# A change to a kernel

A Trainium2 kernel in Tile for eight cores. Each change is traced through the code before it is run; then its result is given, and at the end why.

## The inputs

From the reference program:

~~~python
kernel_name = 'mk_adaln_d1_jaxref_r8_2eb056'
~~~

The reference program's inputs, by name, type and shape, before any split over the cores:

~~~text
L0_attn_x: bfloat16 [2, 1024, 128]
L0_attn_W_dq: bfloat16 [128, 32]
L0_attn_W_uq: bfloat16 [32, 128]
L0_attn_W_dkv: bfloat16 [128, 32]
L0_attn_W_uk: bfloat16 [32, 128]
L0_attn_W_uv: bfloat16 [32, 128]
L0_attn_W_o: bfloat16 [128, 128]
L0_ffn_Wr1: bfloat16 [128, 32]
L0_ffn_br1: bfloat16 [32]
L0_ffn_Wr2: bfloat16 [32, 8]
L0_ffn_br2: bfloat16 [8]
L0_ffn_Ws1: bfloat16 [128, 512]
L0_ffn_bs1: bfloat16 [512]
L0_ffn_Ws2: bfloat16 [512, 128]
L0_ffn_bs2: bfloat16 [128]
L0_ffn_We1: bfloat16 [8, 128, 512]
L0_ffn_be1: bfloat16 [8, 512]
L0_ffn_We2: bfloat16 [8, 512, 128]
L0_ffn_be2: bfloat16 [8, 128]
L0_c: bfloat16 [2, 128]
L0_wmod: bfloat16 [128, 768]
~~~

## The kernel

This version passes the check below.

~~~python
import concourse.bass as bass
from concourse import mybir
import ml_dtypes
import numpy as np
F32 = mybir.dt.float32
BF16 = mybir.dt.bfloat16
ALU = mybir.AluOpType
ACTF = mybir.ActivationFunctionType
AX = mybir.AxisListType
ENG = mybir.EngineType
RG = [list(range(8))]
NEG = -1.0e30
S_LEN = 1024
NT = 8
NWARM = 0
T2 = 128
ORDER = [3, 7, 6, 5, 4, 2, 1, 0]
PIECES = [[3, 5, 6, 7], [0, 1, 2, 4]]
def runs(tiles):
    r = []
    for j, t in enumerate(tiles):
        if r and r[-1][1] + r[-1][2] == t:
            r[-1][2] += 1
        else:
            r.append([j, t, 1])
    return r
def input_shard_spec():
    cols = (None, ("core_b", "hbm"))
    return {
        "L0_attn_x": ("core_a", None, None),
        "L0_c": ("core_a", None),
        "L0_attn_W_uq": cols,
        "L0_attn_W_uk": cols,
        "L0_attn_W_uv": cols,
    }
def bc(ap, shape):
    return ap.to_broadcast(shape)
def kernel(tc, ins, outs):
    nc = tc.nc
    out = outs[0][:]
    ins = {k: v[:] for k, v in ins.items()}
    pe, act, dve, pool = nc.tensor, nc.scalar, nc.vector, nc.gpsimd
    import contextlib
    with contextlib.ExitStack() as ctx:
        ctx.enter_context(tc.manual_schedule(engines={ENG.Activation, ENG.PE, ENG.DVE, ENG.SP}))
        sb = ctx.enter_context(tc.sbuf_pool(name="sb", bufs=1))
        wk = ctx.enter_context(tc.sbuf_pool(name="wk", bufs=2))
        ps_mx = ctx.enter_context(tc.psum_pool(name="ps_mx", bufs=2))
        ps_ex = ctx.enter_context(tc.psum_pool(name="ps_ex", bufs=4))
        def bank(shape, dt, name):
            return ps_ex.tile(shape, dt, name=name, tag="ex")
        x = ins["L0_attn_x"]
        xs = sb.tile([128, NT, 128], BF16, name="xs")
        xr = x[0].rearrange("(t p) c -> p t c", p=128)
        crow = sb.tile([1, 128], BF16, name="crow")
        wmod = sb.tile([128, 6, 128], BF16, name="wmod")
        wmr = ins["L0_wmod"].rearrange("k (s d) -> k s d", s=6)
        wd = sb.tile([128, 64], BF16, name="wd")
        wu = sb.tile([32, 96], BF16, name="wu")
        for i, n in enumerate(("uq", "uk", "uv")):
            nc.gpsimd.dma_start(out=wu[:, 32 * i:32 * i + 32], in_=ins["L0_attn_W_" + n])
        nc.sync.dma_start(out=crow[:], in_=ins["L0_c"])
        nc.sync.dma_start(out=xs[:, 0:4, :], in_=xr[:, 0:4, :])
        nc.sync.dma_start(out=wd[:, 0:32], in_=ins["L0_attn_W_dq"])
        nc.sync.dma_start(out=wd[:, 32:64], in_=ins["L0_attn_W_dkv"])
        nc.sync.dma_start(out=wmod[:, 0:2, :], in_=wmr[:, 0:2, :])
        nc.sync.dma_start(out=xs[:, 4:8, :], in_=xr[:, 4:8, :])
        ftab = np.zeros((8, 128, 6), dtype=np.float32)
        for r in range(8):
            ftab[r, :, r // 4] = 1.0
            ftab[r, :, 2 + r % 4] = 1.0
        fd = nc.inline_tensor(ftab, name="c_flags")
        eye = np.eye(128, dtype=np.float32)
        mq = np.where(np.tril(np.ones((128, 128))) > 0, 0.0, NEG).astype(np.float32)
        cd = nc.inline_tensor(np.concatenate([eye, mq, mq.T], axis=1).astype(ml_dtypes.bfloat16), name="c_masks")
        masks = sb.tile([128, 3, 128], BF16, name="masks")
        nc.scalar.dma_start(out=masks[:], in_=cd[:].rearrange("p (a b) -> p a b", a=3))
        identb = masks[:, 0, :]
        maskq = masks[:, 1, :]
        maskt = masks[:, 2, :]
        identf = sb.tile([128, 128], F32, name="identf")
        wmask = sb.tile([128, 896], BF16, name="wmask")
        pool.memset(wmask[:, 0:384], 0.0)
        pool.memset(wmask[:, 512:896], 0.0)
        pool.tensor_copy(wmask[:, 384:512], maskq)
        wmaskt = sb.tile([128, 896], BF16, name="wmaskt")
        pool.memset(wmaskt[:, 0:384], 0.0)
        pool.memset(wmaskt[:, 512:896], 0.0)
        pool.tensor_copy(wmaskt[:, 384:512], maskt)
        cent = sb.tile([128, 128], F32, name="cent")
        wz = sb.tile([128, 512], BF16, name="wz")
        dve.memset(wz[:], 0.0)
        dm = ps_mx.tile([128, 2, 512], F32, name="dm", tag="mx")
        qps = ps_mx.tile([128, 2, 512], F32, name="qps", tag="mx")
        def warm(n):
            for _ in range(n):
                pe.matmul(dm[:, 0, :], lhsT=wz[:, 0:128], rhs=wz[:], start=True, stop=True)
        warm(4)
        act.preload_act_table(ACTF.Exp)
        ones1 = sb.tile([1, 1], BF16, name="ones1")
        dve.memset(ones1[:], 1.0)
        mhalf = sb.tile([128, NT], F32, name="mhalf")
        pool.memset(mhalf[:], -0.5)
        econst = sb.tile([128, 8], F32, name="econst")
        pool.memset(econst[:], 2.718281828459045)
        Qc = sb.tile([128, NT, 4, 32], BF16, name="Qc")
        Kc = sb.tile([128, NT, 4, 32], BF16, name="Kc")
        Vt = sb.tile([128, NT, 4, 32], BF16, name="Vt")
        dve.memset(Qc[:, :, :, 24:32], 0.0)
        dve.memset(Kc[:, :, :, 25:32], 0.0)
        dve.memset(Kc[:, :, :, 24:25], 1.0)
        pool.memset(Vt[:, :, :, 9:32], 0.0)
        pool.memset(Vt[:, :, :, 8:9], 1.0)
        cps = bank([128, 512], F32, "cps")
        pe.matmul(cps[:, 0:1], lhsT=crow[:], rhs=ones1[:], start=True, stop=True)
        warm(2)
        th = sb.tile([128, 1], F32, name="th")
        act.activation(th[:], cps[:, 0:1], ACTF.Tanh, scale=0.5)
        scu = sb.tile([128, 1], F32, name="scu")
        dve.scalar_tensor_tensor(scu[:], th[:], 1.0, cps[:, 0:1], ALU.add, ALU.mult)
        sc = sb.tile([128, 1], F32, name="sc")
        dve.tensor_scalar(sc[:], scu[:], 0.5, None, ALU.mult)
        sch = sb.tile([128, 2], BF16, name="sch")
        dve.tensor_scalar(sch[:, 0:1], scu[:], 0.5, None, ALU.mult)
        dve.tensor_tensor(sch[:, 1:2], sc[:], sch[:, 0:1], ALU.subtract)
        xT = sb.tile([128, S_LEN], BF16, name="xT")
        qkv = sb.tile([128, NT, 96], F32, name="qkv")
        st = sb.tile([128, NT, 6], F32, name="st")
        rstd = [sb.tile([128, 4], F32, name=f"rstd{i}") for i in range(2)]
        dd = [sb.tile([128, 4], F32, name=f"dd{i}") for i in range(2)]
        d2 = [sb.tile([128, 4], F32, name=f"d2{i}") for i in range(2)]
        s2 = [sb.tile([128, 4], F32, name=f"s2{i}") for i in range(2)]
        ve = [sb.tile([128, 4], F32, name=f"ve{i}") for i in range(2)]
        KQT = sb.tile([128, 2, S_LEN], BF16, name="KQT")
        KT = KQT[:, 0, :]
        QT = KQT[:, 1, :]
        KTs = sb.tile([128, S_LEN], BF16, name="KTs")
        QTm = sb.tile([128, S_LEN], BF16, name="QTm")
        def stats_a(ts):
            for t in ts:
                dve.bn_stats(st[:, t, :], xs[:, t, :])
        def stats_b(hf):
            stats_c(hf)
            stats_d(hf)
        def stats_c(hf):
            hs = slice(4 * hf, 4 * hf + 4)
            dve.tensor_tensor(dd[hf][:], st[:, hs, 1], st[:, hs, 4], ALU.subtract)
            dve.scalar_tensor_tensor(s2[hf][:], st[:, hs, 2], 128e-5, st[:, hs, 5], ALU.add, ALU.add)
        def stats_d(hf):
            dve.scalar_tensor_tensor(d2[hf][:], dd[hf][:], 0.25, dd[hf][:], ALU.mult, ALU.mult)
            dve.scalar_tensor_tensor(ve[hf][:], s2[hf][:], 1.0 / 128, d2[hf][:], ALU.mult, ALU.add)
            pool.tensor_tensor(rstd[hf][:], ve[hf][:], mhalf[:, 0:4], ALU.pow)
        def xtrans(hf):
            cs = slice(512 * hf, 512 * hf + 512)
            xps = bank([128, 4, 128], BF16, "xps")
            for j in range(4):
                pe.transpose(xps[:, j, :], xs[:, 4 * hf + j, :], identb)
            act.copy(xT[:, cs], xps[:].rearrange("p a b -> p (a b)"))
        dve.tensor_scalar(cent[:], identb, -1.0 / 128, None, ALU.add)
        stats_a(range(0, 4))
        stats_b(0)
        wps = bank([32, 256], BF16, "wps")
        pe.transpose(wps[:, 0:128], wd[:, 0:32], identb)
        pe.transpose(wps[:, 128:256], wd[:, 32:64], identb)
        wdt = sb.tile([32, 256], BF16, name="wdt")
        act.copy(wdt[:], wps[:])
        mps = bank([128, 512], F32, "mps")
        for i, seg in enumerate((1, 0)):
            pe.matmul(mps[:, i:i + 1], lhsT=wmod[:, seg, :], rhs=sch[:, 0:1], start=True, stop=False)
            pe.matmul(mps[:, i:i + 1], lhsT=wmod[:, seg, :], rhs=sch[:, 1:2], start=False, stop=True)
        ca1 = sb.tile([128, 1], F32, name="ca1")
        act.activation(ca1[:], mps[:, 0:1], ACTF.Copy, bias=1.0)
        sa1 = sb.tile([128, 1], F32, name="sa1")
        act.copy(sa1[:], mps[:, 1:2])
        weff_ps = bank([128, 512], F32, "weff_ps")
        pe.matmul(weff_ps[:, 0:32], lhsT=wdt[:, 0:128], rhs=wu[:, 0:32], start=True, stop=True)
        pe.matmul(weff_ps[:, 32:96], lhsT=wdt[:, 128:256], rhs=wu[:, 32:96], start=True, stop=True)
        wp = sb.tile([128, 96], F32, name="wp")
        xtrans(0)
        dve.tensor_scalar(wp[:], weff_ps[:, 0:96], ca1[:], None, ALU.mult)
        weff = sb.tile([128, 96], F32, name="weff")
        w2ps = bank([128, 512], F32, "w2ps")
        pe.matmul(w2ps[:, 0:96], lhsT=cent[:], rhs=wp[:], start=True, stop=True)
        wh = sb.tile([128, 96], BF16, name="wh")
        wl = sb.tile([128, 96], BF16, name="wl")
        act.copy(wh[:], w2ps[:, 0:96])
        act.copy(weff[:], weff_ps[:, 0:96])
        stats_a(range(4, 6))
        dve.tensor_tensor(wl[:], w2ps[:, 0:96], wh[:], ALU.subtract)
        stats_a(range(6, 8))
        xtrans(1)
        cst = sb.tile([128, 96], F32, name="cst")
        q4 = [qps[:, hf, :].rearrange("p (a b) -> p a b", a=4) for hf in range(2)]
        def qkv_mm(hf):
            for j in range(4):
                t = 4 * hf + j
                pe.matmul(q4[hf][:, j, 0:96], lhsT=xT[:, 128 * t:128 * t + 128], rhs=wh[:], start=True, stop=False)
                pe.matmul(q4[hf][:, j, 0:96], lhsT=xT[:, 128 * t:128 * t + 128], rhs=wl[:], start=False, stop=True)
        def qkv_ev(hf, c):
            hs = slice(4 * hf, 4 * hf + 4)
            w = c.stop - c.start
            dve.tensor_tensor(qkv[:, hs, c], q4[hf][:, :, c], bc(rstd[hf][:].unsqueeze(2), [128, 4, w]), ALU.mult)
        qf = [sb.tile([128, 4, 32], F32, name=f"qf{hf}") for hf in range(2)]
        def heads(ap):
            return ap.rearrange("p t (h d) -> p t h d", h=4)
        def k_split(hf):
            hs = slice(4 * hf, 4 * hf + 4)
            kin = heads(qkv[:, hs, 32:64])
            dve.tensor_copy(Kc[:, hs, :, 0:8], kin)
            act.copy(Kc[:, hs, :, 16:24], kin)
            dve.tensor_tensor(Kc[:, hs, :, 8:16], kin, Kc[:, hs, :, 0:8], ALU.subtract)
        def q_split(hf, eng):
            hs = slice(4 * hf, 4 * hf + 4)
            qin = heads(qf[hf][:])
            eng.tensor_tensor(qf[hf][:], qkv[:, hs, 0:32], bc(cst[:, 0:32].unsqueeze(1), [128, 4, 32]), ALU.add)
            eng.tensor_copy(Qc[:, hs, :, 0:8], qin)
            act.copy(Qc[:, hs, :, 8:16], qin)
            eng.tensor_tensor(Qc[:, hs, :, 16:24], qin, Qc[:, hs, :, 0:8], ALU.subtract)
        def act_ev(hf, c):
            for j in range(4):
                act.activation(qkv[:, 4 * hf + j, c], q4[hf][:, j, c], ACTF.Copy, scale=rstd[hf][:, j:j + 1])
        def split_v(hf):
            hs = slice(4 * hf, 4 * hf + 4)
            vf = sb.tile([128, 4, 32], F32, name=f"vf{hf}")
            pool.tensor_tensor(vf[:], qkv[:, hs, 64:96], bc(cst[:, 64:96].unsqueeze(1), [128, 4, 32]), ALU.add)
            pool.tensor_copy(Vt[:, hs, :, 0:8], heads(vf[:]))
        def ktrans(hf, i):
            cs = slice(512 * hf, 512 * hf + 512)
            src = (Kc, Qc)[i]
            tps = bank([128, 512], BF16, "ktps")
            for j in range(4):
                pe.transpose(tps[:, 128 * j:128 * j + 128],
                             src[:, 4 * hf + j, :, :].rearrange("p h d -> p (h d)"), identb)
            if i == 0:
                act.copy(KQT[:, i, cs], tps[:])
                for p in range(2):
                    nc.sync.dma_start(out=KTs[64 * p:64 * p + 64, cs], in_=KQT[64 - 64 * p:128 - 64 * p, 0, cs])
            elif hf:
                act.copy(KQT[:, i, cs], tps[:])
            else:
                dve.tensor_copy(KQT[:, i, cs], tps[:])
        CQ, CK, CV = slice(0, 32), slice(32, 64), slice(64, 96)
        qkv_mm(0)
        cops = bank([128, 512], F32, "cops")
        pe.matmul(cops[:, 0:96], lhsT=bc(sa1[:], [128, 128]), rhs=weff[:], start=True, stop=True)
        act.copy(cst[:], cops[:, 0:96])
        stats_c(1)
        qkv_ev(0, CK)
        qkv_ev(0, CQ)
        qkv_mm(1)
        k_split(0)
        stats_d(1)
        q_split(0, dve)
        warm(2)
        ktrans(0, 0)
        ktrans(0, 1)
        act_ev(1, slice(0, 64))
        act_ev(0, CV)
        act_ev(1, CV)
        q_split(1, pool)
        dve.tensor_copy(identf[:], identb)
        w1 = sb.tile([128, 9, 512], BF16, name="w1")
        w2 = sb.tile([128, 9, 4, 128], BF16, name="w2")
        nc.sync.dma_start(out=wmod[:, 2:6, :], in_=wmr[:, 2:6, :])
        wo = sb.tile([128, 128], BF16, name="wo")
        nc.sync.dma_start(out=wo[:], in_=ins["L0_attn_W_o"])
        pid = nc.sync.partition_id()
        flags = sb.tile([128, 6], F32, name="flags")
        nc.sync.dma_start(out=flags[:], in_=fd[bass.ds(pid, 1), :, :].rearrange("o p f -> (o p) f"))
        b1 = sb.tile([128, 128], BF16, name="b1")
        b2 = sb.tile([9, 128], BF16, name="b2")
        wr1 = sb.tile([128, 32], BF16, name="wr1")
        wr2 = sb.tile([33, 8], BF16, name="wr2")
        br1r = sb.tile([1, 32], BF16, name="br1r")
        FI = sb.tile([128, 6, 128], BF16, name="FI")
        dve.memset(b1[64:96, :], 0.0)
        r1s = [sb.tile([33, T2], BF16, name=f"r1_{i}") for i in range(2)]
        Gs = [sb.tile([T2, 9], BF16, name=f"G_{i}") for i in range(2)]
        for i in range(2):
            pool.memset(r1s[i][32:33, :], 1.0)
            pool.memset(Gs[i][:, 8:9], 1.0)
        iota8 = sb.tile([128, 8], F32, name="iota8")
        pool.iota(iota8[:], pattern=[[1, 8]], base=0, channel_multiplier=0,
                  allow_small_or_imprecise_dtypes=True)
        sbT = sb.tile([128, 1], F32, name="sbT")
        cbT = sb.tile([128, 1], F32, name="cbT")
        gs = sb.tile([128, 2, 128], F32, name="gs")
        gab = sb.tile([128, 2, 128], F32, name="gab")
        wob = sb.tile([128, 128], BF16, name="wob")
        br1 = sb.tile([32, 1], F32, name="br1")
        gbt = gab[:, 1, :]
        rgb = sb.tile([128, 128], F32, name="rgb")
        def clampg(dst, src, nm, shape):
            hi = wk.tile(shape, F32, name="hi" + nm, tag="ghi")
            lo = wk.tile(shape, F32, name="lo" + nm, tag="glo")
            sg = wk.tile(shape, F32, name="sg" + nm, tag="gsg")
            pool.tensor_scalar(hi[:], src, 0.25, None, ALU.max)
            pool.tensor_scalar(lo[:], src, -0.25, None, ALU.min)
            pool.tensor_scalar(sg[:], src, 0.0, None, ALU.is_ge)
            pool.tensor_tensor(hi[:], hi[:], lo[:], ALU.subtract)
            pool.tensor_tensor(hi[:], hi[:], sg[:], ALU.mult)
            pool.tensor_tensor(dst, hi[:], lo[:], ALU.add)
        def mod():
            gaps = bank([128, 512], F32, "gaps")
            for i, seg in enumerate((2, 5)):
                o = slice(128 * i, 128 * i + 128)
                for k in range(2):
                    pe.matmul(gaps[:, o], lhsT=bc(sch[:, k:k + 1], [128, 128]), rhs=wmod[:, seg, :],
                              start=(k == 0), stop=(k == 1))
            for i, seg in enumerate((3, 4)):
                for k in range(2):
                    pe.matmul(gaps[:, 256 + i:257 + i], lhsT=wmod[:, seg, :], rhs=sch[:, k:k + 1],
                              start=(k == 0), stop=(k == 1))
            pe.matmul(gaps[0:32, 260:261], lhsT=br1r[:], rhs=ones1[:], start=True, stop=True)
            act.copy(gs[:].rearrange("p b c -> p (b c)"), gaps[:, 0:256])
            act.copy(sbT[:], gaps[:, 256:257])
            act.activation(cbT[:], gaps[:, 257:258], ACTF.Copy, bias=1.0)
            act.copy(br1[:], gaps[0:32, 260:261])
            clampg(gab[:], gs[:], "a", [128, 2, 128])
            pool.tensor_tensor(wob[:], gab[:, 0, :], wo[:], ALU.mult)
        pm = sb.tile([128, NT, 2, 4], F32, name="pm")
        def chunks(qt):
            n = 128 * (qt + 1)
            return [(0, n)] if n <= 512 else [(0, 512), (512, n)]
        class MUnit:
            def __init__(self, qt, p, a, b):
                self.qt, self.p, self.a, self.b = qt, p, a, b
                self.last = b == 128 * (qt + 1)
            def masks(self):
                self.mx = ps_mx.tile([128, 2, 512], F32, name="mx", tag="mx")
                n = self.b - self.a
                w = 512
                pe.matmul(self.mx[:, 0, 0:w], lhsT=identb, rhs=wmask[:, 512 - n:512 - n + w] if self.last else wz[:],
                          start=True, stop=False, skip_group_check=True)
                if self.last:
                    for j in (1,):
                        pe.matmul(self.mx[:, j, self.b - 128 - self.a:self.b - self.a], lhsT=identb, rhs=maskq,
                                  start=True, stop=False, skip_group_check=True)
            def scores(self):
                qt, a, b, mx = self.qt, self.a, self.b, self.mx
                h0 = 2 * self.p
                for j in range(2):
                    hp = slice(32 * (h0 + j), 32 * (h0 + j) + 32)
                    pe.matmul(mx[:, j, 0:b - a], lhsT=QT[hp, 128 * qt:128 * qt + 128], rhs=KT[hp, a:b],
                              start=not self.last and j > 0, stop=True, skip_group_check=True,
                              tile_position=(32 * (h0 + j), 0))
                if a == 0 and self.last:
                    dve.tensor_reduce(Qc[:, qt, h0:h0 + 2, 24:25], mx[:, :, 0:b], AX.X, ALU.max, negate=True)
                else:
                    dve.tensor_reduce(pm[:, qt, a // 512, h0:h0 + 2], mx[:, :, 0:b - a], AX.X, ALU.max)
                    if a:
                        dve.tensor_reduce(Qc[:, qt, h0:h0 + 2, 24:25],
                                          pm[:, qt, :, h0:h0 + 2].rearrange("p s h -> p h s"), AX.X, ALU.max,
                                          negate=True)
        def fin(qt, p):
            q0 = 128 * qt
            rows = slice(64 - 64 * p, 128 - 64 * p)
            tps = bank([128, 512], F32, "ftps")
            pe.matmul(tps[rows, 0:128], lhsT=Qc[:, qt, 2 * p:2 * p + 2, :].rearrange("p h d -> p (h d)"), rhs=identb,
                      start=True, stop=True, tile_position=(0, 64 - 64 * p))
            act.copy(QTm[rows, q0:q0 + 128], tps[rows, 0:128])
        pts = {}
        tail = [False]
        class EUnit:
            def __init__(self, qt, p, a, b):
                self.qt, self.p, self.a, self.b = qt, p, a, b
                self.ks = list(range(a // 128, b // 128))
                self.last = b == 128 * (qt + 1)
            def masks(self):
                used = self.b - self.a
                if tail[0] and self.qt != 1:
                    self.ex2 = ps_mx.tile([128, 2, 512], F32, name="ex2", tag="mx")
                    self.exs = [self.ex2[:, 0, :], self.ex2[:, 1, :]]
                else:
                    self.ex2 = None
                    self.exs = [bank([128, 512], F32, "ex") for _ in range(2)]
                self.wide = self.qt < 4
                n = used if tail[0] else 512
                if self.wide:
                    pe.matmul(self.exs[0][:, 0:n], lhsT=identb,
                              rhs=wmaskt[:, 512 - used:512 - used + n] if self.last else wz[:, 0:n],
                              start=True, stop=False, skip_group_check=True)
                elif self.last:
                    pe.matmul(self.exs[0][:, used - 128:used], lhsT=identb, rhs=maskt, start=True,
                              stop=False, skip_group_check=True)
                if self.last:
                    for j in (1,):
                        pe.matmul(self.exs[j][:, used - 128:used], lhsT=identb, rhs=maskt, start=True,
                                  stop=False, skip_group_check=True)
            def scores(self):
                q0 = 128 * self.qt
                h0 = 2 * self.p
                for i, k in enumerate(self.ks):
                    for j in range(2):
                        g = (h0 + j + 2) % 4
                        hs_ = slice(32 * g, 32 * g + 32)
                        pe.matmul(self.exs[j][:, 128 * i:128 * i + 128], lhsT=KTs[hs_, 128 * k:128 * k + 128],
                                  rhs=QTm[hs_, q0:q0 + 128], start=(i == 0 and not self.last and (j > 0 or not self.wide)), stop=True,
                                  skip_group_check=True, tile_position=(32 * g, 0))
            def exps(self):
                used = self.b - self.a
                h0 = 2 * self.p
                if self.ex2 is not None:
                    pt2 = wk.tile([128, 2, 512], BF16, name="pt2", tag="pt2", bufs=6)
                    act.activation(pt2[:, :, 0:used], self.ex2[:, :, 0:used], ACTF.Exp, scale=float(8 ** -0.5))
                    for j in range(2):
                        for i, k in enumerate(self.ks):
                            pts[self.qt, h0 + j, k] = pt2[:, j, 128 * i:128 * i + 128]
                    return
                for j in range(2):
                    pt = wk.tile([128, 512], BF16, name="pt", tag="pt", bufs=28)
                    act.activation(pt[:, 0:used], self.exs[j][:, 0:used], ACTF.Exp, scale=float(8 ** -0.5))
                    for i, k in enumerate(self.ks):
                        pts[self.qt, h0 + j, k] = pt[:, 128 * i:128 * i + 128]
        def piece_of(qt):
            for pi, tl in enumerate(PIECES):
                if qt in tl:
                    return pi, tl.index(qt)
        accs = {}
        snds = {}
        def fill(d, n):
            for _ in range(n):
                pe.matmul(d[:], lhsT=wz[:, 0:128], rhs=wz[:], start=True, stop=True)
        def pv(qt):
            abank = bank([128, 512], F32, "accT")
            accT = abank[:, 0:128]
            for k in range(qt + 1):
                for h in range(4):
                    pe.matmul(accT[32 * h:32 * h + 32, :], lhsT=Vt[:, k, h, :], rhs=pts[qt, h, k],
                              start=(k == 0), stop=(k == qt), skip_group_check=True, tile_position=(0, 32 * h))
            accs[qt] = wk.tile([128, 128], F32, name="accs", tag="accs", bufs=3)
            if tail[0]:
                dve.tensor_copy(accs[qt][:], accT)
            else:
                act.copy(accs[qt][:], accT)
        def norm(qt):
            pi, j = piece_of(qt)
            if pi not in snds:
                snds[pi] = sb.tile([128, 8, 4, 8], BF16, name=f"snd{pi}")
            nbank = bank([128, 512], F32, "nrm")
            nrm = nbank[:, 0:36]
            selr = identf[:].rearrange("p (h d) -> p h d", h=4)[:, :, 0:9]
            pe.matmul(nrm, lhsT=accs[qt][:], rhs=selr, start=True, stop=True)
            nv = nrm.rearrange("p (h d) -> p h d", h=4)
            rc = wk.tile([128, 4], F32, name="rc", tag="rc")
            dve.reciprocal(rc[:], nv[:, :, 8])
            dve.tensor_tensor(snds[pi][:, j:8:4, :, :], bc(nv[:, :, 0:8].unsqueeze(1), [128, 2, 4, 8]),
                              bc(rc[:].unsqueeze(1).unsqueeze(3), [128, 2, 4, 8]), ALU.mult)
        def norm_first(nt):
            if 1 not in snds:
                snds[1] = sb.tile([128, 8, 4, 8], BF16, name="snd1")
            nbank = bank([128, 512], F32, "nrm")
            selr = identf[:].rearrange("p (h d) -> p h d", h=4)[:, :, 0:9]
            for j in range(nt):
                pe.matmul(nbank[:, 36 * j:36 * j + 36], lhsT=accs[PIECES[1][j]][:], rhs=selr, start=True, stop=True,
                          skip_group_check=True)
            nv = nbank[:, 0:36 * nt].rearrange("p (t h d) -> p t h d", t=nt, h=4)
            rc = wk.tile([128, nt, 4], F32, name="rcf", tag="rcf")
            dve.reciprocal(rc[:], nv[:, :, :, 8])
            for g in range(2):
                dve.tensor_tensor(snds[1][:, 4 * g:4 * g + nt, :, :], nv[:, :, :, 0:8],
                                  bc(rc[:].unsqueeze(3), [128, nt, 4, 8]), ALU.mult)
        rcvs = {}
        def send(pi):
            rcv = sb.tile([128, 8, 32], BF16, name=f"rcv{pi}")
            with tc.collective(replica_groups=RG, shared_outs=[rcv[:]], sems=1) as cc:
                n = cc.remote_dma_broadcast_einops(rcv[:], snds[pi][:].rearrange("p s h d -> p s (h d)"),
                                                   remote_sem=cc.sems[0], rearrange="R p S f -> S p R f")
                cc.wait_inc(cc.sems[0], n, acquire=[rcv[:]])
            rcvs[pi] = rcv
        class Piece:
            pass
        def post_stages(pi):
            P = Piece()
            P.pi = pi
            def s0():
                atp = bank([128, T2], F32, "atp")
                for g in range(2):
                    pe.matmul(atp[:], lhsT=rcvs[pi][:, 4 * g:4 * g + 4, :].rearrange("p r f -> p (r f)"),
                              rhs=FI[:, g, :], start=(g == 0), stop=(g == 1))
                att_t = wk.tile([128, T2], BF16, name="att_t", tag="att_t")
                dve.tensor_copy(att_t[:], atp[:])
                P.att_t = att_t
            def s1():
                yps = bank([T2, 128], F32, "yps")
                for j, t in enumerate(PIECES[pi]):
                    pe.matmul(yps[:], lhsT=FI[:, 2 + j, :], rhs=xs[:, t, :], start=(j == 0), stop=False)
                pe.matmul(yps[:], lhsT=P.att_t[:], rhs=wob[:], start=False, stop=True)
                st2 = wk.tile([T2, 6], F32, name="st2", tag="st2")
                dve.bn_stats(st2[:], yps[:])
                mv = wk.tile([T2, 2], F32, name="mv", tag="mv")
                dve.bn_aggr(mv[:], st2[:])
                ve2 = wk.tile([T2, 1], F32, name="ve2", tag="ve2")
                dve.tensor_scalar(ve2[:], mv[:, 1:2], 1e-5, None, ALU.add)
                P.x1 = sb.tile([T2, 128], F32, name=f"x1_{pi}")
                act.copy(P.x1[:], yps[:])
                rs2 = wk.tile([T2, 1], F32, name="rs2", tag="rs2")
                pool.tensor_tensor(rs2[:], ve2[:], mhalf[0:T2, 0:1], ALU.pow)
                P.yps, P.mv, P.rs2 = yps, mv, rs2
            def s1b():
                yps, mv, rs2 = P.yps, P.mv, P.rs2
                xn = wk.tile([T2, 128], F32, name="xn", tag="xn")
                P.xg = sb.tile([T2, 128], F32, name=f"xg_{pi}")
                pool.tensor_tensor(P.xg[:], P.x1[:], rgb[:], ALU.mult)
                dve.tensor_scalar(xn[:], yps[:], mv[:, 0:1], rs2[:], ALU.subtract, ALU.mult)
                P.xn = xn
            def s2():
                htp = bank([128, T2], F32, "htp")
                pe.transpose(htp[:], P.xn[:], identf[0:T2, 0:T2])
                P.hT = wk.tile([128, T2], BF16, name="hT", tag="hT")
                dve.tensor_scalar(P.hT[:], htp[:], cbT[:], sbT[:], ALU.mult, ALU.add)
            def r0():
                rps = bank([32, T2], F32, "rps")
                pe.matmul(rps[:], lhsT=wr1[:], rhs=P.hT[:], start=True, stop=True)
                dve.tensor_scalar(r1s[pi][0:32, :], rps[:], br1[:], 0.0, ALU.add, ALU.max)
            def r1_():
                lps = bank([T2, 8], F32, "lps")
                pe.matmul(lps[:], lhsT=r1s[pi][:], rhs=wr2[:], start=True, stop=True)
                g8 = wk.tile([T2, 8], F32, name="g8", tag="g8")
                i8 = wk.tile([T2, 8], mybir.dt.uint32, name="i8", tag="i8")
                lg = wk.tile([T2, 8], F32, name="lg", tag="lg")
                dve.tensor_copy(lg[:], lps[:])
                dve.max_with_indices(g8[:], i8[:], lg[:])
                nb = wk.tile([T2, 1], F32, name="nb", tag="nb")
                dve.tensor_scalar(nb[:], g8[:, 0:1], -0.5, None, ALU.mult)
                P.t8 = wk.tile([T2, 8], F32, name="t8", tag="t8")
                act.activation(P.t8[:], g8[:], ACTF.Tanh, bias=nb[:], scale=0.5)
                i8f = wk.tile([T2, 2], F32, name="i8f", tag="i8f")
                dve.tensor_copy(i8f[:], i8[:, 0:2])
                oh = wk.tile([T2, 2, 8], F32, name="oh", tag="oh")
                for k in range(2):
                    dve.tensor_scalar(oh[:, k, :], iota8[0:T2, :], i8f[:, k:k + 1], 0.5, ALU.is_equal, ALU.mult)
                P.op = wk.tile([T2, 8], F32, name="op", tag="op")
                P.om = wk.tile([T2, 8], F32, name="om", tag="om")
                dve.tensor_tensor(P.op[:], oh[:, 0, :], oh[:, 1, :], ALU.add)
                dve.tensor_tensor(P.om[:], oh[:, 1, :], oh[:, 0, :], ALU.subtract)
            def r2():
                den = wk.tile([T2, 8], F32, name="den", tag="den")
                dve.tensor_scalar(den[:], P.t8[:], -1.0, 1.0, ALU.mult, ALU.add)
                rden = wk.tile([T2, 8], F32, name="rden", tag="rden")
                dve.reciprocal(rden[:], den[:])
                ge = wk.tile([T2, 8], F32, name="ge", tag="ge")
                dve.scalar_tensor_tensor(ge[:], P.t8[:], 1.0, rden[:], ALU.add, ALU.mult)
                gz = wk.tile([T2, 1], F32, name="gz", tag="gz")
                dve.reduce_sum(gz[:], ge[:], AX.X)
                gr = wk.tile([T2, 1], F32, name="gr", tag="gr")
                dve.reciprocal(gr[:], gz[:])
                gd = wk.tile([T2, 1], F32, name="gd", tag="gd")
                dve.scalar_tensor_tensor(gd[:], ge[:, 1:2], ge[:, 0:1], gr[:], ALU.subtract, ALU.mult)
                P.tw = wk.tile([T2, 1], F32, name="tw", tag="tw")
                act.activation(P.tw[:], gd[:], ACTF.Tanh, scale=0.25)
            def r3():
                P.wgt = wk.tile([T2, 8], F32, name="wgt", tag="wgt")
                dve.scalar_tensor_tensor(P.wgt[:], P.om[:], P.tw[:], P.op[:], ALU.mult, ALU.add)
                dve.tensor_copy(Gs[pi][:, 0:8], P.wgt[:])
            def r4():
                gtp = bank([9, T2], BF16, "gtp")
                pe.transpose(gtp[:], Gs[pi][:], identb[0:T2, 0:T2])
                P.GT = wk.tile([9, T2], BF16, name="GT", tag="GT")
                dve.tensor_copy(P.GT[:], gtp[:])
            return P, [s0, s1, s1b, s2, r0, r1_, r2, r3, r4]
        order = [0, 1, 2, 3, 4, 5, 6, 7, 8]
        def ffn_stages(P):
            pairs = [order[g:g + 2] for g in range(0, 9, 2)]
            hold = {}
            oph = {}
            hpss = {}
            def upb(gi):
                es = pairs[gi]
                hps = ps_mx.tile([128, 2, 512], F32, name="hps", tag="mx")
                for i, e in enumerate(es):
                    g, r = (2, 64) if e == 8 else (i, 32 * i + 4 * e)
                    gp = slice(32 * g, 32 * g + 32)
                    pe.matmul(hps[:, i, :].rearrange("p (j t) -> p j t", j=4), lhsT=b1[gp, :],
                              rhs=bc(identb[gp, r:r + 4].unsqueeze(2), [32, 4, T2]), start=True, stop=False,
                              skip_group_check=True, tile_position=(32 * g, 0))
                hpss[gi] = hps
            def up(gi):
                es = pairs[gi]
                if gi not in hpss:
                    upb(gi)
                hps = hpss[gi]
                for i, e in enumerate(es):
                    for j in range(4):
                        pe.matmul(hps[:, i, j * T2:j * T2 + T2], lhsT=w1[:, e, 128 * j:128 * j + 128], rhs=P.hT[:],
                                  start=False, stop=True, skip_group_check=True)
                a = wk.tile([128, 2, 512], BF16, name="aT", tag="aT", bufs=3)
                act.activation(a[:, 0:len(es), 0:4 * T2], hps[:, 0:len(es), 0:4 * T2], ACTF.Silu)
                hold[gi] = a
            def down(gi):
                es = pairs[gi]
                a = hold[gi]
                ops = bank([T2, 2, 128], F32, "ops")
                for i, e in enumerate(es):
                    for j in range(4):
                        pe.matmul(ops[:, i, :], lhsT=a[:, i, j * T2:j * T2 + T2], rhs=w2[:, e, j, :],
                                  start=(j == 0), stop=(j == 3 and e != 8))
                    if e == 8:
                        pe.matmul(ops[:, i, :], lhsT=P.GT[:], rhs=b2[:], start=False, stop=True)
                oph[gi] = ops
            def accum(gi):
                es = pairs[gi]
                ops = oph[gi]
                if gi == 0:
                    P.acc = sb.tile([T2, 128], F32, name=f"facc{P.pi}")
                for i, e in enumerate(es):
                    if e == 0:
                        dve.scalar_tensor_tensor(P.acc[:], ops[:, i, :], P.wgt[:, e:e + 1], P.xg[:], ALU.mult,
                                                 ALU.add)
                    elif e == 8:
                        P.osh = ops[:, i, :]
                    else:
                        dve.scalar_tensor_tensor(P.acc[:], ops[:, i, :], P.wgt[:, e:e + 1], P.acc[:], ALU.mult,
                                                 ALU.add)
            def done():
                pi = P.pi
                dve.tensor_tensor(P.acc[:], P.osh, P.acc[:], ALU.add)
                o = sb.tile([T2, 128], BF16, name=f"o{pi}")
                dve.tensor_tensor(o[:], P.acc[:], gbt, ALU.mult)
                og = sb.tile([T2, 8, 128], BF16, name=f"og{pi}")
                with tc.collective(replica_groups=RG, shared_outs=[og[:]], sems=1) as cc:
                    n = cc.remote_dma_broadcast_einops(og[:], o[:], remote_sem=cc.sems[0], repeat="R p f -> S p R f")
                    cc.wait_inc(cc.sems[0], n, acquire=[og[:]])
                for j, t0, n in runs(PIECES[pi]):
                    for b in range(2):
                        nc.sync.dma_start(
                            out=out[b, 128 * t0:128 * t0 + 128 * n, :].rearrange("(r p) c -> p r c", p=128),
                            in_=og[:, 4 * b + j:4 * b + j + n, :])
            return ([lambda gi=gi: up(gi) for gi in range(5)], [lambda gi=gi: down(gi) for gi in range(5)],
                    [lambda gi=gi: accum(gi) for gi in range(5)], [lambda gi=gi: upb(gi) for gi in range(5)], done)
        mlist = []
        for qt in ORDER:
            us = [MUnit(qt, p, a, b) for p in range(2) for a, b in chunks(qt)]
            mlist.extend([[u] for u in us] if qt > 1 else [us])
        ready, fins, todo = [], [], []
        left = {qt: 2 * len(chunks(qt)) for qt in ORDER}
        done_q = []
        cur = [0]
        PA, sA = post_stages(0)
        PB, sB = post_stages(1)
        def norm_q(qt):
            norm(qt)
            done_q.append(qt)
            for pi, tl in enumerate(PIECES):
                if qt in tl and all(t in done_q for t in tl):
                    send(pi)
        def flush_fins(i):
            while fins and fins[0][0] <= i:
                _, qt, p = fins.pop(0)
                fin(qt, p)
                ready.extend(EUnit(qt, p, a, b) for a, b in chunks(qt))
        def slot(i, mus):
            cur[0] = i
            if not mus:
                tail[0] = True
                flush_fins(i)
            eus = [ready.pop(0)] if ready else []
            if eus and ready and eus[0].qt <= 1 and tail[0]:
                eus.append(ready.pop(0))
            for mu in mus:
                mu.masks()
            for eu in eus:
                eu.masks()
            for mu in mus:
                mu.scores()
            for eu in eus:
                eu.scores()
            flush_fins(i - 2)
            for mu in mus:
                if mu.last:
                    fins.append((i, mu.qt, mu.p))
            for eu in eus:
                eu.exps()
            due = [f for d, f in todo if d <= i]
            todo[:] = [(d, f) for d, f in todo if d > i]
            for f in due:
                f()
            for qt in {eu.qt: 0 for eu in eus}:
                left[qt] -= sum(eu.qt == qt for eu in eus)
                if left[qt] == 0:
                    todo.append((i + 1, lambda qt=qt: pv(qt)))
                    todo.append((i + 2, lambda qt=qt: norm_q(qt)))
        def load_weights():
            nc.sync.dma_start(out=b1[0:32, :], in_=ins["L0_ffn_be1"].rearrange("e (j i) -> (e j) i", i=128))
            nc.sync.dma_start(out=b1[32:64, :], in_=ins["L0_ffn_be1"].rearrange("e (j i) -> (e j) i", i=128))
            nc.sync.dma_start(out=b1[64:68, :], in_=ins["L0_ffn_bs1"].rearrange("(j i) -> j i", i=128))
            nc.sync.dma_start(out=b2[0:8, :], in_=ins["L0_ffn_be2"])
            nc.sync.dma_start(out=b2[8:9, :], in_=ins["L0_ffn_bs2"].unsqueeze(0))
            nc.sync.dma_start(out=wr1[:], in_=ins["L0_ffn_Wr1"])
            nc.sync.dma_start(out=wr2[0:32, :], in_=ins["L0_ffn_Wr2"])
            nc.sync.dma_start(out=wr2[32:33, :], in_=ins["L0_ffn_br2"].unsqueeze(0))
            nc.sync.dma_start(out=br1r[:], in_=ins["L0_ffn_br1"].unsqueeze(0))
            nc.sync.dma_start(out=w1[:, 8, :], in_=ins["L0_ffn_Ws1"])
            nc.sync.dma_start(out=w2[:, 8, :, :], in_=ins["L0_ffn_Ws2"].rearrange("(j p) c -> p j c", p=128))
            for e0 in (0, 4):
                nc.sync.dma_start(out=w1[:, e0:e0 + 4, :], in_=ins["L0_ffn_We1"][e0:e0 + 4].rearrange("e c i -> c e i"))
                for e in range(e0, e0 + 4):
                    nc.sync.dma_start(out=w2[:, e, :, :],
                                      in_=ins["L0_ffn_We2"][e].rearrange("(j p) c -> p j c", p=128))
        def half_a():
            k_split(1)
            fill(bank([128, 512], F32, "dmx"), 4)
        def half_b():
            ktrans(1, 1)
            ktrans(1, 0)
            split_v(0)
            split_v(1)
            for i in range(6):
                pool.tensor_scalar(FI[:, i, :], identb, flags[:, i:i + 1], None, ALU.mult)
            load_weights()
        for i, mu in enumerate(mlist):
            slot(i, mu)
            if i == 0:
                half_a()
            if i == 1:
                fin(*fins.pop(0)[1:])
                ready.extend(EUnit(3, 0, a, b) for a, b in chunks(3))
                half_b()
            if i == 12:
                mod()
            if i == 16:
                dve.reciprocal(rgb[:], gbt)
        tail[0] = True
        late = [f for f in fins if f[1] <= 1]
        fins[:] = [f for f in fins if f[1] > 1]
        assert len(late) == 4
        flush_fins(len(mlist))
        def eu_all(eu):
            eu.masks()
            eu.scores()
            eu.exps()
        el = {qt: [e for e in ready if e.qt == qt] for qt in ORDER}
        uA, dA, cA, bA, finA = ffn_stages(PA)
        uB, dB, cB, bB, finB = ffn_stages(PB)
        a0, a1, a1b, a2, ar0, ar1, ar2, ar3, ar4 = sA
        b0, b1_, b1b, b2_, br0, br1_, br2, br3, br4 = sB
        def fin01():
            tps = bank([128, 512], F32, "ftps")
            for qt in range(2):
                for r in range(2):
                    rows = slice(64 - 64 * r, 128 - 64 * r)
                    pe.matmul(tps[rows, 128 * qt:128 * qt + 128],
                              lhsT=Qc[:, qt, 2 * r:2 * r + 2, :].rearrange("p h d -> p (h d)"), rhs=identb,
                              start=True, stop=True, tile_position=(0, 64 - 64 * r), skip_group_check=True)
            dve.tensor_copy(QTm[:, 0:256], tps[:, 0:256])
            for _, qt, p in late:
                el[qt].extend(EUnit(qt, p, a, b) for a, b in chunks(qt))
        def E(qt):
            for e in el[qt]:
                eu_all(e)
        def filler(n):
            d = bank([128, 512], F32, "fill")
            fill(d, n)
        lead = [f for _, f in todo] if not el[4] else [lambda: pv(4), lambda: norm_q(4)]
        seq = [lambda: E(4), lambda: E(2), fin01, a0, lambda: E(1), lambda: E(0),
               lambda: act.preload_act_table(ACTF.Silu), lead[0], a1, lambda: pv(2), lambda: filler(3), lead[1],
               lambda: pv(1), lambda: pv(0), a1b, lambda: filler(3), bA[0], a2, lambda: norm_first(3), lambda: send(1),
               ar0, uA[0], ar1, uA[1], ar2, dA[0], b0, ar3, cA[0], uA[2], b1_, dA[1], cA[1], uA[3], ar4, b1b, dA[2],
               cA[2], uA[4], b2_, br0, dA[3], cA[3], uB[0], br1_, dA[4], br2, cA[4], uB[1], br3, finA, dB[0], cB[0],
               uB[2], br4, dB[1], cB[1], uB[3], dB[2], cB[2], uB[4], dB[3], cB[3], dB[4], cB[4], finB]
        for f in seq:
            f()
~~~

## The check

Each version is built for the chip and then run in the instruction-level simulator with its race detector on. The run must end, and the outputs must be finite and agree with the reference within bounds. A version can fail by a data race, a semaphore race, a deadlock, NaN or inf, wrong values, a read of memory that it has not written, or a refusal by the build. The simulator fills memory that was never written with NaN and refuses most reads of bytes that still belong to an earlier tile. Tile gives a tile its slot at its first write; tiles of one tag take their slots in the order in which the code first writes them, while other ready work may be reordered; a deadlock over slots is found when the kernel is built.

## Change 1, to the kernel above

~~~diff
--- before.py
+++ after.py
@@ -14,8 +14,8 @@
 NT = 8
 NWARM = 0
 T2 = 128
-ORDER = [3, 7, 6, 5, 4, 2, 1, 0]
-PIECES = [[3, 5, 6, 7], [0, 1, 2, 4]]
+ORDER = [3, 2, 1, 0, 7, 6, 5, 4]
+PIECES = [[0, 1, 2, 3], [4, 5, 6, 7]]
 def runs(tiles):
     r = []
     for j, t in enumerate(tiles):
@@ -368,14 +368,14 @@
                 self.last = b == 128 * (qt + 1)
             def masks(self):
                 used = self.b - self.a
-                if tail[0] and self.qt != 1:
+                if tail[0]:
                     self.ex2 = ps_mx.tile([128, 2, 512], F32, name="ex2", tag="mx")
                     self.exs = [self.ex2[:, 0, :], self.ex2[:, 1, :]]
                 else:
                     self.ex2 = None
                     self.exs = [bank([128, 512], F32, "ex") for _ in range(2)]
-                self.wide = self.qt < 4
-                n = used if tail[0] else 512
+                self.wide = self.qt < 4 or tail[0]
+                n = 512
                 if self.wide:
                     pe.matmul(self.exs[0][:, 0:n], lhsT=identb,
                               rhs=wmaskt[:, 512 - used:512 - used + n] if self.last else wz[:, 0:n],
@@ -655,7 +655,7 @@
                 tail[0] = True
                 flush_fins(i)
             eus = [ready.pop(0)] if ready else []
-            if eus and ready and eus[0].qt <= 1 and tail[0]:
+            if eus and ready and eus[0].b - eus[0].a + ready[0].b - ready[0].a <= 640:
                 eus.append(ready.pop(0))
             for mu in mus:
                 mu.masks()
@@ -665,11 +665,13 @@
                 mu.scores()
             for eu in eus:
                 eu.scores()
+            if len(eus) == 2:
+                eus[0].exps()
             flush_fins(i - 2)
             for mu in mus:
                 if mu.last:
                     fins.append((i, mu.qt, mu.p))
-            for eu in eus:
+            for eu in eus[-1:]:
                 eu.exps()
             due = [f for d, f in todo if d <= i]
             todo[:] = [(d, f) for d, f in todo if d > i]
@@ -708,6 +710,11 @@
             for i in range(6):
                 pool.tensor_scalar(FI[:, i, :], identb, flags[:, i:i + 1], None, ALU.mult)
             load_weights()
+        a0, a1, a1b, a2, ar0, ar1, ar2, ar3, ar4 = sA
+        b0, b1_, b1b, b2_, br0, br1_, br2, br3, br4 = sB
+        nm = len(mlist)
+        for k, f in enumerate((a0, a1, a1b, a2)):
+            todo.append((nm - 5 + k, f))
         for i, mu in enumerate(mlist):
             slot(i, mu)
             if i == 0:
@@ -716,46 +723,27 @@
                 fin(*fins.pop(0)[1:])
                 ready.extend(EUnit(3, 0, a, b) for a, b in chunks(3))
                 half_b()
-            if i == 12:
+            if i == nm - 10:
                 mod()
-            if i == 16:
+            if i == nm - 8:
                 dve.reciprocal(rgb[:], gbt)
         tail[0] = True
-        late = [f for f in fins if f[1] <= 1]
-        fins[:] = [f for f in fins if f[1] > 1]
-        assert len(late) == 4
-        flush_fins(len(mlist))
+        flush_fins(nm)
         def eu_all(eu):
             eu.masks()
             eu.scores()
             eu.exps()
-        el = {qt: [e for e in ready if e.qt == qt] for qt in ORDER}
         uA, dA, cA, bA, finA = ffn_stages(PA)
         uB, dB, cB, bB, finB = ffn_stages(PB)
-        a0, a1, a1b, a2, ar0, ar1, ar2, ar3, ar4 = sA
-        b0, b1_, b1b, b2_, br0, br1_, br2, br3, br4 = sB
-        def fin01():
-            tps = bank([128, 512], F32, "ftps")
-            for qt in range(2):
-                for r in range(2):
-                    rows = slice(64 - 64 * r, 128 - 64 * r)
-                    pe.matmul(tps[rows, 128 * qt:128 * qt + 128],
-                              lhsT=Qc[:, qt, 2 * r:2 * r + 2, :].rearrange("p h d -> p (h d)"), rhs=identb,
-                              start=True, stop=True, tile_position=(0, 64 - 64 * r), skip_group_check=True)
-            dve.tensor_copy(QTm[:, 0:256], tps[:, 0:256])
-            for _, qt, p in late:
-                el[qt].extend(EUnit(qt, p, a, b) for a, b in chunks(qt))
-        def E(qt):
-            for e in el[qt]:
-                eu_all(e)
         def filler(n):
             d = bank([128, 512], F32, "fill")
             fill(d, n)
-        lead = [f for _, f in todo] if not el[4] else [lambda: pv(4), lambda: norm_q(4)]
-        seq = [lambda: E(4), lambda: E(2), fin01, a0, lambda: E(1), lambda: E(0),
-               lambda: act.preload_act_table(ACTF.Silu), lead[0], a1, lambda: pv(2), lambda: filler(3), lead[1],
-               lambda: pv(1), lambda: pv(0), a1b, lambda: filler(3), bA[0], a2, lambda: norm_first(3), lambda: send(1),
-               ar0, uA[0], ar1, uA[1], ar2, dA[0], b0, ar3, cA[0], uA[2], b1_, dA[1], cA[1], uA[3], ar4, b1b, dA[2],
+        print("tail", [(e.qt, e.p, e.a) for e in ready], len(todo), done_q)
+        early = [f for qt in ORDER[:-1] if any(e.qt == qt for e in ready)
+                 for f in (lambda qt=qt: pv(qt), lambda qt=qt: norm_q(qt))]
+        seq = [*[lambda e=e: eu_all(e) for e in ready], *[f for _, f in todo], *early,
+               lambda: act.preload_act_table(ACTF.Silu), bA[0], lambda: pv(4), ar0, uA[0], lambda: norm_q(4), ar1,
+               uA[1], ar2, dA[0], b0, ar3, cA[0], uA[2], b1_, dA[1], cA[1], uA[3], ar4, b1b, dA[2],
                cA[2], uA[4], b2_, br0, dA[3], cA[3], uB[0], br1_, dA[4], br2, cA[4], uB[1], br3, finA, dB[0], cB[0],
                uB[2], br4, dB[1], cB[1], uB[3], dB[2], cB[2], uB[4], dB[3], cB[3], dB[4], cB[4], finB]
         for f in seq:
~~~

### Trace

1. The diff, in order.
- `ORDER` becomes [3,2,1,0,7,6,5,4] and `PIECES` becomes [[0..3],[4..7]]. This touches the slot schedule, `snds`, `rcvs`, the residual tiles in `s1` and the output runs.
- `EUnit.masks`: in the tail every unit takes `ex2` (tag mx); `wide` is true in the tail; `n = 512`.
- `slot`: two E units are paired if their widths sum to at most 640. With two, `eus[0].exps()` moves ahead of `flush_fins`. Touches tag ex (4 banks).
- a0, a1, a1b, a2 enter `todo` at nm-5 onward; `mod()` moves to nm-10 and `rgb` to nm-8.
- `late`, `fin01`, `E`, `lead`, `norm_first(3)` and two `filler` calls leave; `seq` starts with the remaining units, `todo` and `early`.

2. Length of `mlist`. Tiles 3 and 2 give 2 entries each, tiles 1 and 0 one entry of two units each, and 7, 6, 5, 4 give 4 each (two chunks, two p). nm = 22, so `mod` runs at 12, `rgb` at 14, and a0..a2 at 17..20.

3. First trips by hand.
- Slots 0, 1: M(3,p0), M(3,p1). After slot 1, `fin(3,0)` runs and E(3,0) is ready.
- Slot 2: E(3,0). Slot 3: no E unit, `eus[-1:]` is empty; `flush_fins(1)` gives E(3,1).
- Slot 4: E(3,1), fin(2,0). Slot 5: E(2,0), fin(2,1), pv(3). Slot 6: E(2,1), fin(1,0), fin(1,1), norm(3).
- Slot 7: E(1,0)+E(1,1), 512 <= 640, so paired; fin(0,0), fin(0,1), pv(2). Slot 8: E(0,0)+E(0,1), norm(2), pv(1).
- Slot 9: no E; fin(7,0), norm(1), pv(0). Slot 10: norm(0), `done_q` = [3,2,1,0], `send(0)`.
Are keys 4..7 needed before they exist? Tiles 3..0 use keys below 512 only; `ktrans(1,1)` and `ktrans(1,0)` are issued after slot 1 and M(7) is first at slot 6. `ktrans(1,1)` also reads column 24 of `Qc` as zero before any reduce of tiles 4..7 writes it.

4. Bank pressure in the paired slot 7. E(1,0) takes two ex banks and E(1,1) the other two, so all four are open. `fin(0,0)` then needs one. Can it wait on something behind it? `if len(eus) == 2: eus[0].exps()` puts both activations that free the first two banks ahead of the `fin` matmuls and copies; the two `ftps` tiles take them. On ACT the order is two exps, two `fin` copies, two exps, then pv(2)'s copy. pv(2) takes a bank freed by work already issued. No cycle. Slot 8 has no `fin`, so its norm(2) and pv(1) follow all four exps.

5. Middle and late trips.
- Slots 10..13: E(7) four units, pairs refused (512+512). pv(7) at 14, norm(7) at 15.
- Slots 14..17: E(6), 512+384 = 896 refused. pv(6) at 18, norm(6) at 19.
- Slots 18..21: E(5), 512+256 = 768 refused. At 21, left[5] = 0 and `todo` gets pv(5), norm(5). fin(4,0) runs at 21 and fin(4,1) in `flush_fins(nm)`.
After the loop `ready` holds four units of tile 4, `todo` holds pv(5) and norm_q(5), and `early` is empty because none of 3,2,1,0,7,6,5 remains. Then `pv(4)` and `norm_q(4)` complete [7,6,5,4], so `send(1)` is issued before b0 reads `rcvs[1]`.

6. `yps` is held across slots. a1 at 18 allocates it, a1b at 19 makes the last read (`xn`). Slot 18 uses E two banks, `yps`, pv(6). Slot 19 takes two for E(5,0,512), and fin(5,1) wants one more. If slots rotate, that one is `yps`'s and fin's matmul waits on `xn`. Does `xn` wait on that matmul? `xn` needs `mv`, `rs2` (GpSimd) and `yps`; ahead of it on DVE stand only slot 19's M reduces, whose scores precede fin on PE. The copy to `x1` is in slot 18 on ACT. The wait therefore resolves; if any free slot may be taken, pv(6)'s bank serves too.

7. Operands of the moved stages. a0 at 17 reads `rcvs[0]` (sent at 10, acquired by `cc.wait_inc`) and `FI` (half_b). a1 reads `wob`, written by `mod` at 12. a1b reads `rgb`, written at 14 from `gab`. a2 reads `cbT`, `sbT` from `mod`. Each has its writer earlier in the code under that name, and Tile supplies the semaphores.

8. Tail `EUnit` values. E(4,·,0,512) is not last: `wz[:, 0:512]` with start=True zeroes bank 0; j = 0 scores have start False and add onto zero. In bank 1 the first score has start=True and later blocks find cleared bits and overwrite. E(4,·,512,640): used = 128, window `wmaskt[:, 384:896]` fits 896 columns and puts `maskt` at columns 0..127; bank 1 gets `maskt` by its own start matmul. The Trainium skill's PSUM page states that a start clears the whole bank's bits on the quadrants it writes (here all four) and a later write without it adds where the bit is set and overwrites elsewhere, which makes each of these sums right. The exp reads only `0:used`, all written.

9. Tail slots. Four `ex2` tiles over two mx slots: the third waits for the first's exp, already issued. `bA[0]` takes mx next and keeps it until `uA[0]`, with no other mx tile between. pt2 needs 4 of 6. pt needs 8 for a tile of 28. accs never exceeds 3, since each norm follows its pv before the next two.

10. Piece arithmetic. norm writes `snds[pi][:, j:8:4]`, j = index in the piece; `s1` selects `xs` of `PIECES[pi][j]` through FI[2+j], set for r % 4 = j. `runs([0,1,2,3])` = [[0,0,4]], giving out rows 0..511 from `og[:, 4b:4b+4]`; the second gives [[0,4,4]], rows 512..1023. All eight tiles are stored once per batch. Shapes agree at [128,4,128].

11. Removed code. `fin01` covered tiles 0 and 1, now done by `fin` at slots 6 and 7. `norm_first` filled tiles 0, 1 and 2 of `snds[1]`; `norm` builds it on first use at norm(7). Fillers fed no reader. From b0 onward the order of ffn stages is as before, and the longest-held bank (`P.osh` until finA) sees the same successors. `cur` and `print` have no effect on the build.

12. Weighing. No fault was found. The riskiest spot is the four-bank pair at slot 7, closed by the early `eus[0].exps()`; next is `yps` held over fin(5,1), closed by `xn` depending on nothing behind that matmul. The collective's inner engine waits are not printed, but each core sends before any of its consumers wait. The forecast is that the version passes.

Verdict before the run: it passes the check (chance of passing: 87 in 100).

### Result

The version passed the check.

## Why change 1 passed

A near version deadlocked:

~~~text
concourse.bass_interp.DeadlockException: Deadlock detected!
Tile ftps_576 (needed by I-577, InstMatmult from kernel.py::359) is waiting for a slot of tag 'ex' of pool 'ps_ex' (bufs=4); all of that tag's slots are held by ex_556, ex_557, ex_560, ex_561.
If the tiles on a line above must be live at the same time, raise bufs= for their tag or give some of them another tag.
Core 0, ins I-578, InstTensorCopy from kernel.py::361 deadlocked waiting for instruction I-577, InstMatmult from kernel.py::359 to complete in instruction I-578
Core 0, ins I-580, InstMatmult from kernel.py::359 deadlocked waiting for instruction I-577, InstMatmult from kernel.py::359 to start in instruction I-580
[cut]
~~~

From that version to this one:

~~~diff
--- before.py
+++ after.py
@@ -666,9 +666,11 @@
             for eu in eus:
                 eu.scores()
+            if len(eus) == 2:
+                eus[0].exps()
             flush_fins(i - 2)
             for mu in mus:
                 if mu.last:
                     fins.append((i, mu.qt, mu.p))
-            for eu in eus:
+            for eu in eus[-1:]:
                 eu.exps()
             due = [f for d, f in todo if d <= i]
~~~

The tightest place is slot 7. There `slot` pairs the two units of query tile 1: 256 + 256 = 512 columns, within the 640 limit. Each opens two tiles of tag `ex`, so `ps_ex` with `bufs=4` is full. In the same slot `flush_fins(i - 2)` runs `fin(0,0)` and `fin(0,1)`, each needing an `ex` tile.

The line that keeps this right is `eus[0].exps()` under `if len(eus) == 2:`, ahead of `flush_fins`. The first unit's two exps, whose scores are already issued, free two banks, and the two `ftps` tiles can take them. `eus[-1:]` then runs only the second unit's exps.

The near version ran both units' exps after `flush_fins`. Its message says `ftps_576` waits while `ex_556, ex_557, ex_560, ex_561` hold every slot. The matmul I-577 has no bank, and I-578, the `act.copy` two lines below it in `fin` (lines 359 and 361 in the message), waits for I-577. The exps that would free a bank come after that copy in ScalarE's program, and `tc.manual_schedule`, which lists `ENG.Activation`, keeps that written order. The count of four comes from the code and the message.

Slot 8 pairs tile 0 but has no `fin`, so it does not meet this case. The simulator pass settles nothing about the chip.

The trace in hindsight. Step 4 decided it: four open `ex` banks, two `fin` tiles, and the early `eus[0].exps()` between them; the near version's message names the same four held tiles and the waiting `ftps`. Recounted and right: 22 entries in `mlist`, the slots of steps 3 and 5, the sums 512, 768, 896 and 1024, four `pt2` tiles of six, and the window `wmaskt[:, 384:896]`.

Step 6 rested on a guess about how slots are chosen and argued both cases; the pass settles that `yps` held over `fin(5,1)` builds and runs, not which slot was taken. Step 12 left the collective's unprinted inner waits open; the pass shows no simulator fault there.

To carry over. When units that hold a pool's slots are paired in a manually ordered kernel, count the open tiles at the next first write of that tag, and check that the reads freeing a slot stand before any instruction on their engine that waits for the new tile.
